# A change to a kernel

A Trainium2 kernel in raw Bass. Each change is traced through the code before it is run; then its result is given, and at the end why.

## The inputs

From the reference program:

~~~python
kernel_name = 'mk_metaformer_d4_conv_nhwc768_r4_90e6b5'
~~~

The reference program's inputs, by name, type and shape:

~~~text
x: float32 [1, 16, 16, 192]
L0_conv_wq: float32 [12, 16, 192]
L0_conv_bq: float32 [12, 16]
L0_conv_wk: float32 [12, 16, 192]
L0_conv_bk: float32 [12, 16]
L0_conv_wv: float32 [12, 16, 192]
L0_conv_bv: float32 [12, 16]
L0_conv_rel_pos_h: float32 [31, 16]
L0_conv_rel_pos_w: float32 [31, 16]
L0_conv_proj_w: float32 [192, 192]
L0_conv_proj_b: float32 [192]
L0_ffn_Wg: float32 [192, 8]
L0_ffn_W1: float32 [8, 192, 768]
L0_ffn_b1: float32 [8, 768]
L0_ffn_W2: float32 [8, 768, 192]
L0_ffn_b2: float32 [8, 192]
L1_conv_qkv_w: float32 [192, 576]
L1_conv_qkv_b: float32 [576]
L1_conv_proj_w: float32 [192, 192]
L1_conv_proj_b: float32 [192]
L1_conv_rel_pos_h: float32 [63, 16]
L1_conv_rel_pos_w: float32 [63, 16]
L1_ffn_Wr: float32 [192, 8]
L1_ffn_br: float32 [8]
L1_ffn_Wfc: float32 [8, 192, 768]
L1_ffn_bfc: float32 [8, 768]
L1_ffn_Wproj: float32 [8, 768, 192]
L1_ffn_bproj: float32 [8, 192]
L2_conv_qkv_w: float32 [192, 576]
L2_conv_qkv_b: float32 [576]
L2_conv_proj_w: float32 [192, 192]
L2_conv_proj_b: float32 [192]
L2_conv_rel_pos_h: float32 [63, 16]
L2_conv_rel_pos_w: float32 [63, 16]
L2_ffn_ln1_w: float32 [192]
L2_ffn_ln2_w: float32 [192]
L2_ffn_c_attn_w: float32 [576, 192]
L2_ffn_c_proj_w: float32 [192, 192]
L2_ffn_w_g: float32 [8, 192]
L2_ffn_c_fc: float32 [8, 192, 768]
L2_ffn_c_proj_e: float32 [8, 768, 192]
L3_conv_gate_w: float32 [8, 192]
L3_conv_w1: float32 [8, 768, 192]
L3_conv_b1: float32 [8, 768]
L3_conv_w2: float32 [8, 192, 768]
L3_conv_b2: float32 [8, 192]
L3_conv_ws1: float32 [768, 192]
L3_conv_bs1: float32 [768]
L3_conv_ws2: float32 [192, 768]
L3_conv_bs2: float32 [192]
L3_ffn_Wg_s: float32 [1, 192, 384]
L3_ffn_Wu_s: float32 [1, 192, 384]
L3_ffn_Wd_s: float32 [1, 384, 192]
L3_ffn_Wg_r: float32 [8, 192, 384]
L3_ffn_Wu_r: float32 [8, 192, 384]
L3_ffn_Wd_r: float32 [8, 384, 192]
L3_ffn_W_router: float32 [192, 8]
L3_ffn_expert_bias: float32 [8]
~~~

## The kernel

This version passes the check below. Parts that the changes do not touch are left out, as marked.

~~~python
from contextlib import ExitStack
import concourse.bass as bass
# ... lines 3 to 8 stand in the diff
AX = mybir.AxisListType
P = 128
SIDE = 16
T = SIDE * SIDE
TT = T // P
C = 192
KC = 2
CH = C // KC
CR = C - P
NH = 12
HD = C // NH
SLOT = 64
PAIRS = NH // 2
GROUPS = NH // 4
REL = 2 * SIDE - 1
RELS = 2 * REL
RELW = RELS * NH
RELH = RELW // KC
E = 8
# ... lines 28 to 32 left out
CONST = {}
_at = 0
for _name, _n in (("ident", P), ("earlier", P), ("ones", P), ("iota", E), ("onehot", TT * 2 * SIDE), ("rowhot", TT * SIDE), ("places", 64),
                  ("causal", P)):
    CONST[_name] = slice(_at, _at + _n)
    _at += _n
CONST_W = _at
ATTN = (dict(rel=True, eps=1e-6), dict(rel=True, eps=1e-6), dict(rel=True, eps=1e-6), dict(rel=False, eps=1e-5))
MOE = (
    dict(n=8, act="relu", b=True, rbias=False, over_all=True, cap=False, eps=1e-5),
    dict(n=8, act="gelu_tanh", b=True, rbias=True, over_all=False, cap=False, eps=1e-5),
    dict(n=8, act="gelu", b=False, rbias=False, over_all=False, cap=True, eps=1e-5),
    dict(n=9, act="gelu", b=True, rbias=False, over_all=False, cap=False, eps=1e-6),
    dict(n=9, act="glu", b=False, rbias=True, over_all=False, cap=False, eps=1e-5),
)
CHUNKS = 2 * HB
ROWS = (P, CR + 1)
SLOTS = 3 * T
EARLY = SLOTS - 2 * T
USED = SLOTS - 32
GROUP_KINDS = (("static",) * 2 + ("dynamic",) * 4, ("static",) * 2 + ("dynamic",) * 4, ("static",) * 4,
               ("shared",) * 2 + ("static",) * 2 + ("dynamic",) * 4, ("shared",) * 2 + ("static",) * 2 + ("dynamic",) * 4)
GROUP0 = [sum(len(kinds) for kinds in GROUP_KINDS[:m]) for m in range(6)]
SHARED = [kinds.count("shared") for kinds in GROUP_KINDS]
ROUTED = [len(kinds) - SHARED[m] for m, kinds in enumerate(GROUP_KINDS)]
ROUTED0 = [sum(ROUTED[:m]) for m in range(6)]
DYN0 = [sum(kinds.count("dynamic") for kinds in GROUP_KINDS[:m]) for m in range(6)]
OPEN = (0, 1, None, 2, 3)
BIAS = (0, 1, None, 2, None)
# ... lines 62 to 67 stand in the diff
LN_OF = {(kind, n): TT * (k + (2 if k >= BLOCKS.index(("attn", 3)) else 1)) for k, (kind, n) in enumerate(BLOCKS)}
def metaformer_kernel(nc, a, out):
    ctx = ExitStack()
    with ctx:
        def sb(name, shape, dt=F32):
            return ctx.enter_context(nc.sbuf_tensor(name, shape, dt))
        def sem(name):
            return ctx.enter_context(nc.semaphore(name))
        x = sb("x", [P, TT, C])
        tln = sb("tln", [P, TT, C])
        stats = {eps: sb(f"stats_{name}", [P, TT, 9]) for name, eps in (("a", 1e-6), ("b", 1e-5))}
        moments = sb("moments", [P, TT, 2])
        minus_half = sb("minus_half", [P, TT])
        rstd = sb("rstd", [P, TT])
        xn = sb("xn", [P, TT, C + 1])
        xT = sb("xT", [P, KC, T])
        consts = sb("consts", [P, CONST_W])
        ident = consts[:, CONST["ident"]]
# ... lines 86 to 122 left out
        disp = sb("disp", [P, TT, USED], F32R)
        xn_hi, xn_lo = sb("xn_hi", [P, TT, 2 * P], F32R), sb("xn_lo", [P, TT, 2 * P], F32R)
        hplace = sb("hplace", [P, 768])
        hT = sb("hT", [P, CHUNKS * P])
        yplace = sb("yplace", [P, C])
        ylast = sb("ylast", [P, C])
        combT = sb("combT", [P, 2, T])
        wr = sb("wr", [P, 5, KC, E])
        rbias = sb("rbias", [P, 2, TT, E])
        b1T = sb("b1T", [9 * CHUNKS, 3, P])
        lnw = sb("lnw", [CH, 2, KC])
        lnm = sb("lnm", [P, KC])
        later = sb("later", [P, SLOTS - EARLY])
        many = sb("many", [E, E])
        block_id = sb("block_id", [1, 16])
# ... lines 138 to 148 stand in the diff
        rden = sb("rden", [P, TT])
        place = sb("place", [P, TT, E])
        spot = sb("spot", [P, TT, E])
        spots = sb("spots", [P, 2, TT, E])
        spot1 = sb("spot1", [P, 2, TT])
        spot2 = sb("spot2", [P, TT])
        g2 = sb("g2", [P, TT])
        g21 = sb("g21", [P, TT])
        over = sb("over", [E, E])
        blocks = sb("blocks", [E, 1])
        begun = sb("begun", [1, 16, E])
        owner = sb("owner", [1, 16], U32)
        gates = sb("gates", [P, TT, E + 1])
        scratch = nc.dram_tensor("rel_scratch", [3, T, RELW], F32, kind="Internal").ap()
        b1_rows = nc.dram_tensor("b1_rows", [3, 9 * CHUNKS, P], F32, kind="Internal").ap()
        bank = [ctx.enter_context(nc.psum_tensor(f"bank{i}", [P, 512], F32)) for i in range(8)]
        B_QT0, B_QK, B_REL, B_V = (0, 2), (1, 2), (3, 4, 5, 6), (7, 5, 5, 5)
        B_KT, B_QT_FIRST, B_QT_SECOND, B_QT_REST = (0, 1, 2), 3, (0, 1), 4
# ... lines 167 to 173 stand in the diff
        mw_in = [sem(f"moe_small_in{i}") for i in range(5)]
        w1_in = [sem(f"expert_pair_w1_in{p}") for p in range(4)]
        w2_in = [sem(f"expert_pair_w2_in{p}") for p in range(4)]
        b1_in, b1_out, b1_row_in, lnm_in = sem("b1_in"), sem("b1_rows_out"), sem("b1_rows_in"), sem("lnm_in")
        sh_w1_in, sh_w2_in = sem("shared_w1_in"), sem("shared_w2_in")
        rel_out = [sem(f"rel_to_dram{t}") for t in range(TT)]
        rel_in = [sem(f"rel_from_dram{t}") for t in range(TT)]
        y_out = sem("result_out")
        dve_own, minus_half_ready = sem("dve_own"), sem("minus_half_ready")
        pool_ready, warm_ready = sem("pool_constants_ready"), sem("warm_up_operand_ready")
        kst_ready = sem("k_onehots_ready")
        var_ready, rstd_ready, xn_ready = sem("var_ready"), sem("rstd_ready"), sem("xn_ready")
        xT_psum, xT_act, xT_dve = sem("xT_psum"), sem("xT_act"), sem("xT_dve")
        qTs_psum, qTs_ready = sem("qTs_psum"), sem("qTs_ready")
        qk_psum, k_ready = sem("qk_psum"), sem("k_ready")
        rel_psum, rel_dve, rel_act = sem("rel_psum"), sem("rel_copied_dve"), sem("rel_copied_act")
        q_ready, q_rel_ready, q_clear = sem("q_ready"), sem("q_rel_ready"), sem("q_rel_cleared")
        q_rel_pool = sem("q_rel_ready_pool")
        kw_psum, kw_act, kw_dve = sem("keys_w_psum"), sem("keys_w_act"), sem("keys_w_dve")
        v_psum, v_ready = sem("v_psum"), sem("v_ready")
        kT_psum, kT_dve, kT_act = sem("kT_psum"), sem("kT_dve"), sem("kT_act")
        qT_psum, qT_dve, qT_act = sem("qT_psum"), sem("qT_dve"), sem("qT_act")
        s_psum, nmax_ready, exp_ready = sem("scores_psum"), sem("nmax_ready"), sem("exp_ready")
        rinv_ready, rwide_ready, scale_psum = sem("rinv_ready"), sem("rinv_widened"), sem("o_scales_psum")
        scale_ready = sem("o_scales_copied")
        pT_psum, pT_dve, pT_act = sem("pT_psum"), sem("pT_dve"), sem("pT_act")
        o_psum, o_ready = sem("o_psum"), sem("o_ready")
        proj_psum = sem("proj_psum")
        tables_ready, pad_ready, thirds_ready = sem("slot_tables_ready"), sem("weight_rows_cleared"), sem("lnm_cleared")
# ... lines 203 to 208 stand in the diff
        disp_ready, disp2_ready = sem("static_dispatch_ready"), sem("dynamic_dispatch_ready")
        part2_ready, comb1_ready = sem("dynamic_gate_parts_ready"), sem("dynamic_combine_half_ready")
        comb_ready, comb2_ready = sem("static_combine_ready"), sem("dynamic_combine_ready")
        xd_psum, xd_act, xd_dve = sem("static_tokens_psum"), sem("static_tokens_act"), sem("static_tokens_dve")
        xd2_psum, xd2_act, xd2_dve = sem("dynamic_tokens_psum"), sem("dynamic_tokens_act"), sem("dynamic_tokens_dve")
        w1c_act, w1c_pool, w1c_dve = sem("block_w1_copied_act"), sem("block_w1_copied_pool"), sem("block_w1_copied_dve")
        w2c_act, w2c_pool, w2c_dve = sem("block_w2_copied_act"), sem("block_w2_copied_pool"), sem("block_w2_copied_dve")
        hp_psum, hp_ready = sem("hidden_psum"), sem("hidden_ready")
        silu_ready, glu_ready = sem("silu_ready"), sem("glu_ready")
        hT_psum, hT_act, hT_dve = sem("hiddenT_psum"), sem("hiddenT_act"), sem("hiddenT_dve")
        combT_psum, combT_ready = sem("combT_psum"), sem("combT_ready")
        yp_psum, yp_ready, sum_psum = sem("group_out_psum"), sem("group_out_ready"), sem("sum_psum")
        sh_psum, acc_done = sem("shared_out_psum"), sem("result_ready")
        def ln_bank(t, rows):
            return bank[B_LN[t]][0:rows, 0:KC * P].rearrange("p (k n) -> p k n", k=KC)
# ... lines 224 to 269 left out
        def _(sp):
# ... lines 271 to 315 left out
            def load_small(m):
# ... lines 317 to 322 left out
                if MOE[m]["rbias"]:
                    for t in range(TT):
                        sp.dma_start(rbias[:, m // 4, t], a[f"M{m}_rbias"].partition_broadcast(P)).then_inc(mw_in[m], 16)
# ... lines 326 to 328 left out
            sp.dma_start(ident, a["consts"][:, CONST["ident"]]).then_inc(ident_in, 16)
            sp.dma_start(wqkv[0:CH, 0], a["A0_wqkv"]).then_inc(wqkv0_in, 16)
            load_attn(0)
            sp.dma_start(consts[:, P:], a["consts"][:, P:]).then_inc(c_in, 16)
# ... lines 333 to 337 left out
            for kind, n in BLOCKS:
                if kind == "attn":
# ... lines 340 to 417 left out
        def _(pool):
# ... lines 419 to 434 left out
            for t in range(TT):
                at = CONST["onehot"].start + t * 2 * SIDE
                oh = consts[:, at:at + 2 * SIDE].unsqueeze(1).broadcast_to([P, NH, 2 * SIDE])
                pool.tensor_copy(k_st[:, t, :, HD:HD + 2 * SIDE], oh).then_inc(kst_ready, 1)
                at = CONST["rowhot"].start + t * SIDE
                oh = consts[:, at:at + SIDE].unsqueeze(1).broadcast_to([P, NH, SIDE])
                pool.tensor_copy(q_st[:, t, :, HD + SIDE:HD + 2 * SIDE], oh).then_inc(kst_ready, 1)
            def attn(n):
# ... lines 443 to 453 left out
                for p in range(PAIRS):
# ... lines 455 to 459 left out
                    for h in range(2):
                        pool.tensor_copy(wide[:, h], rinv[:, p % 2, h].unsqueeze(2).broadcast_to([P, TT, 32])).then_inc(rwide_ready, 1)
            def slot_tables():
                for at in range(0, SLOTS - EARLY, CAP):
                    pool.tensor_scalar(later[:, at:at + CAP], consts[:, CONST["places"]], float(32 + at), None, ALU.add)\
# ... lines 465 to 467 left out
                pool.tensor_scalar(many[:, :], consts[0:E, CONST["iota"]], 32.0, None, ALU.mult).then_inc(tables_ready, 1)
                for k in range(4):
                    pool.wait_ge(tables_ready, tables + 1 + k)
                    pool.tensor_scalar(block_id[:, 4 * k:4 * k + 4], consts[0:1, CONST["iota"]][:, 0:4], 4.0, float(k), ALU.mult, ALU.add)\
                        .then_inc(tables_ready, 1)
            def moe(m):
# ... lines 474 to 477 left out
                for first, end in ends:
                    at = min(first, P)
                    ins = pool.tensor_tensor(xn_lo[:, :, first:end], xn[:, :, at:at + end - first], xn_hi[:, :, first:end].bitcast(F32), ALU.subtract)
# ... lines 481 to 483 left out
                for t in range(TT):
                    pool.wait_ge(disp_ready, TT * m + t + 1)
                    pool.tensor_tensor(comb[:, t, 0:places].rearrange("p (e c) -> p e c", e=E),
                                       disp[:, t, 0:places].bitcast(F32).rearrange("p (e c) -> p e c", e=E),
                                       gates[:, t, 0:E].unsqueeze(2).broadcast_to([P, E, width(m)]), ALU.mult)\
# ... lines 489 to 492 left out
                if MOE[m]["b"]:
                    n = MOE[m]["n"]
                    pool.wait_ge(tail_ready, 2 * OPEN[m] + 1)
                    pool.tensor_copy(comb[:, :, USED:USED + n], gates[:, :, 0:n]).then_inc(tail_ready, 1)
                pool.wait_ge(owner_ready, OPEN[m] + 1)
                _, ids = nc.values_load_multi_w_load_instructions(owner[0:1, 4:8], engines=[mybir.EngineType.Pool], min_val=0, max_val=E - 1)
                n1, n2 = w1_width(m), a[f"M{m}_w2"].shape[2]
                def w1_copy(d):
                    if d:
                        pool.wait_ge(hp_psum, 2 * (GROUP0[m] + SHARED[m] + STATIC_GROUPS + d))
                    else:
                        for p in range(4):
                            pool.wait_ge(w1_in[p], 16 * W1_LOADS[m])
                        pool.wait_ge(b1_row_in, 16 * (OPEN[m] + 1 if MOE[m]["b"] else 3))
                    pool.tensor_copy(sw1[:, 1, 0:n1], rw1[:, bass.ds(ids[d], 1), 0:n1].rearrange("p a n -> p (a n)")).then_inc(w1c_pool, 1)
                def w2_copy(d):
                    if d:
                        pool.wait_ge(yp_psum, ROUTED0[m] + STATIC_GROUPS + d)
                    else:
                        for p in range(4):
                            pool.wait_ge(w2_in[p], 16 * (m + 1))
                    pool.tensor_copy(sw2[:, 1, 0:n2], rw2[:, bass.ds(ids[d], 1), 0:n2].rearrange("p a n -> p (a n)")).then_inc(w2c_pool, 1)
                w1_copy(0)
                pool.wait_ge(part2_ready, OPEN[m] + 1)
                for t in range(TT):
                    part = comb[:, t, EARLY:USED]
                    pool.tensor_scalar(part, later[:, 0:USED - EARLY], spot1[:, 0, t:t + 1], g21[:, t:t + 1], ALU.is_equal, ALU.mult)\
                        .then_inc(comb1_ready, 1)
                w2_copy(0)
                for d in range(1, 4):
                    w1_copy(d)
# ... lines 524 to 529 stand in the diff
            for kind, n in BLOCKS:
                if kind == "attn":
                    if n == 3:
                        ln(nln)
                        nln += 1
                    if n > 0:
                        ln(nln)
                        nln += 1
                    attn(n)
                else:
                    ln(nln)
                    nln += 1
                    moe(n)
        @block.scalar
        def _(act):
            def x_transposed(k, weight):
                kind, n = BLOCKS[k]
# ... lines 547 to 556 left out
                ins.then_inc(xT_act, 1)
            def attn(n):
# ... lines 559 to 590 left out
                def exps(p, *heads):
                    for h in heads or range(2):
                        act.wait_ge(nmax_ready, 2 * (n * PAIRS + p) + h + 1)
                        for t in range(TT):
                            act.activation(probs[:, p % 2, h, t, 0:keys_of(n, t)], scores_bank(p, h)[:, t, 0:keys_of(n, t)], ACT.Exp,
                                           bias=nmax[:, p % 2, h, t:t + 1],
# ... lines 597 to 621 left out
                scales(2)
                if n == 0:
                    act.wait_ge(b1T_ready, 2)
                    act.dma_start(b1_rows[:, 0:E * CHUNKS].rearrange("i r n -> r i n"), b1T[0:E * CHUNKS]).then_inc(b1_out, 16)
                    act.dma_start(b1_rows[2, E * CHUNKS:], b1T[E * CHUNKS:, 2]).then_inc(b1_out, 16)
            def moe(m):
                cfg = MOE[m]
                glu, sh = cfg["act"] == "glu", SHARED[m]
                n1, n2 = w1_width(m), a[f"M{m}_w2"].shape[2]
                act.wait_ge(xn_ready, LN_OF[("moe", m)])
                if split_rows(m):
                    act.activation(xn_hi[:, :, 0:C], xn[:, :, 0:C], ACT.Copy)
                    act.activation(xn_hi[:, :, C:], xn[:, :, P:C], ACT.Copy).then_inc(xn_hi_ready, 1)
                else:
                    act.activation(xn_hi[:, :, 0:C + 1], xn[:, :, :], ACT.Copy).then_inc(xn_hi_ready, 1)
                if m == 0:
                    act.wait_ge(b1_out, 32)
                    act.wait_ge(pad_ready, E)
                    act.dma_start(rw1[CR:CR + 1, :, 768:2 * 768], b1_row(0, 0, E)).then_inc(b1_row_in, 16)
                act.wait_ge(negm_ready, m + 1)
                for t in range(TT):
                    act.activation(expl[:, t, :], logits[:, t, :], ACT.Exp, bias=nmax_l[:, t:t + 1]).then_inc(expl_ready, 1)
                def hidden(g):
                    at = GROUP0[m] + g
                    if glu:
                        act.wait_ge(hp_psum, 2 * at + 1)
                        if g:
                            act.wait_ge(glu_ready, g)
                        act.activation(silu_g, bank[B_HP[at % 2][0]][:, 0:HB * P], ACT.Silu).then_inc(silu_ready, 1)
                        return
                    for b in range(2):
                        act.wait_ge(hp_psum, 2 * at + b + 1)
                        if at and b:
                            act.wait_ge(hT_psum, 2 * at)
                        act.activation(hplace[:, b * 384:(b + 1) * 384], bank[B_HP[at % 2][b]][:, 0:384], FUNC[cfg["act"]])\
                            .then_inc(hp_ready, 1)
                def turned(g):
                    at = GROUP0[m] + g
                    for b in range(2 if g < sh and not glu else 1):
                        act.wait_ge(hT_psum, 2 * at + b + 1 if not glu else 2 * GROUP0[4] + g + 1)
                        act.activation(hT[:, b * 384:(b + 1) * 384], bank[B_HT[b]][:, 0:384], ACT.Copy).then_inc(hT_act, 1)
                def w1_copy(d):
                    if d:
                        act.wait_ge(hp_psum, 2 * (GROUP0[m] + sh + STATIC_GROUPS + d))
                    else:
                        for p in range(4):
                            act.wait_ge(w1_in[p], 16 * W1_LOADS[m])
                        act.wait_ge(b1_row_in, 16 * (OPEN[m] + 1 if cfg["b"] else 3))
# ... lines 670 to 681 left out
                slots = 2 * T if cfg["cap"] else T
                if cfg["cap"]:
                    act.activation(xdT[:, 0, 0:slots], bank[B_XD[0]][:, 0:slots], ACT.Copy, scale=lnm[:, 0:1]).then_inc(xd_act, 1)
# ... lines 685 to 690 left out
                act.activation(xdT[:, 0, 0:slots], bank[B_XD[0]][:, 0:slots], ACT.Copy).then_inc(xd_act, 1)
# ... lines 692 to 696 left out
                act.wait_ge(owner_ready, OPEN[m] + 1)
# ... lines 698 to 700 left out
                act.wait_ge(xd2_psum, 2 * OPEN[m] + 1)
                act.activation(xdT[:, 0, EARLY:USED], bank[B_XD[0]][:, 0:USED - EARLY], ACT.Copy).then_inc(xd2_act, 1)
# ... lines 703 to 707 left out
                    if g + 1 < ROUTED[m]:
                        hidden(sh + g + 1)
                    if 3 <= g + 2 < ROUTED[m]:
                        w1_copy(g)
                    if 3 <= g + 1 < ROUTED[m]:
                        w2_copy(g - 1)
            for k, (kind, n) in enumerate(BLOCKS):
                x_transposed(k, LN_WEIGHT.get((kind, n)))
                if kind == "attn":
                    attn(n)
                else:
                    moe(n)
        @block.tensor
        def _(pe):
            def columns(of, m, t, c):
# ... lines 723 to 729 stand in the diff
                    pe.wait_ge(xn_ready, 2 * n + t + 1)
                    for c in range(KC):
                        at, rows = (c * P, (P, CR + 1)[c]) if moe_next else (c * CH, CH)
                        if BLOCKS[k] == ("moe", 4) and c:
                            pe.matmul(bank[B_LN[t]][CR:P, P:2 * P], xn[:, t, P:C], ident, start=True, stop=True)
# ... lines 735 to 741 stand in the diff
            def attn(n, k):
                if n == 0:
                    pe.wait_ge(wqkv0_in, 16)
                else:
                    pe.wait_ge(aw_in[n], 96 if ATTN[n]["rel"] else 32)
                pe.wait_ge(xT_act, k + 1)
                pe.wait_ge(xT_dve, k + 1)
                if ATTN[n]["rel"]:
                    for h in range(KC):
                        for c in range(KC):
                            ins = pe.matmul(bank[B_QT0[h]][0:CH, 0:T], wqkv[0:CH, n % 2, c, h * CH:(h + 1) * CH],
                                            xT[0:CH, c, :], start=(c == 0), stop=(c == KC - 1))
                        ins.then_inc(qTs_psum, 1)
                def values(*tiles):
                    for t in tiles:
# ... lines 757 to 831 left out
                stay_warm((0, 1, 1, 0)[n], B_S[0][0])
# ... lines 833 to 835 left out
                def scores(p):
# ... lines 837 to 861 left out
                scores(0)
                scores(1)
# ... lines 864 to 910 left out
                stay_warm(3, B_PT[0])
                probs_transposed(0)
                scores(2)
                scores(3)
                probs_transposed(1)
                scales(0)
                scores(4)
# ... lines 918 to 920 left out
                scores(5)
# ... lines 922 to 925 left out
                project(0)
                scales(2)
                values_summed(2)
                project(1)
                project(2)
            def moe(m, k):
                cfg = MOE[m]
                glu, sh, w = cfg["act"] == "glu", SHARED[m], width(m)
                chunks = HB if glu else CHUNKS
                tail = bank[B_TAIL]
                sums = bank[B_SUM]
                opened = []
                slots = 2 * T if cfg["cap"] else T
                def into_sum(t):
                    opened.append(t)
# ... lines 941 to 964 stand in the diff
                              start=True, stop=True).then_inc(begun_psum, 1)
                def static_tokens():
                    if sh:
                        pe.wait_ge(glu_ready if glu else hp_ready, 1 if glu else 2 * GROUP0[m] + 2)
                    pe.wait_ge(xn_hi_ready, m + 1)
                    for t in range(TT):
                        pe.wait_ge(disp_ready, TT * m + t + 1)
                        for c in range(KC):
                            for q, part in enumerate((xn_hi, xn_lo)):
                                if t == 0 and c == 0 and q == 1:
                                    pe.wait_ge(xn_lo_ready, m + 1)
                                ins = pe.matmul(bank[B_XD[c]][0:rows_of(m, c), 0:slots], columns(part, m, t, c), disp[:, t, 0:slots],
                                                start=(t == 0 and q == 0), stop=(t == TT - 1 and q == 1))
                            if t == TT - 1:
                                ins.then_inc(xd_psum, 1)
                def dynamic_tokens():
                    pe.wait_ge(glu_ready if glu else hp_ready, sh + 1 if glu else 2 * (GROUP0[m] + sh) + 2)
                    for t in range(TT):
                        pe.wait_ge(disp2_ready, TT * OPEN[m] + t + 1)
                        for c in range(KC):
                            for q, part in enumerate((xn_hi, xn_lo)):
                                ins = pe.matmul(bank[B_XD[c]][0:rows_of(m, c), 0:USED - EARLY], columns(part, m, t, c), disp[:, t, EARLY:],
# ... lines 987 to 989 left out
                def used(r, n):
                    return n - 1 if r == ROUTED[m] - 1 and not cfg["cap"] else n
                def up(g):
# ... lines 993 to 998 left out
                    elif kind == "static":
                        if r == 0:
                            pe.wait_ge(xd_act, m + 1)
                            if not cfg["cap"]:
                                pe.wait_ge(b1_row_in, 16 * (OPEN[m] + 1 if cfg["b"] else 3))
                        for p in range(r * n // 2, (r + 1) * n // 2):
                            pe.wait_ge(w1_in[p], 16 * W1_LOADS[m])
                    else:
                        d = DYN0[m] + r - STATIC_GROUPS
                        if r == STATIC_GROUPS:
                            pe.wait_ge(xd2_act, OPEN[m] + 1)
                            pe.wait_ge(xd2_dve, OPEN[m] + 1)
                        pe.wait_ge(w1c_act, d + 1)
                        pe.wait_ge(w1c_pool, d + 1)
                        pe.wait_ge(w1c_dve, 2 * (d + 1) - OPEN[m] - (r == ROUTED[m] - 1))
# ... lines 1014 to 1053 left out
                def down(g):
# ... lines 1055 to 1061 left out
                    else:
# ... lines 1063 to 1065 left out
                        pe.wait_ge(w2c_dve, 2 * (d + 1) - OPEN[m] - (r == ROUTED[m] - 1))
                    for c in range(chunks):
# ... lines 1068 to 1076 left out
                        for i in range(used(r, n)):
# ... lines 1078 to 1080 left out
                            else:
                                weights = rw2[:, r * n + i, c * C:(c + 1) * C] if kind == "static" else sw2[:, i, c * C:(c + 1) * C]
                                ins = pe.matmul(tail[i * w:(i + 1) * w, YP], hT[:, c * P + i * w:c * P + (i + 1) * w], weights,
# ... lines 1084 to 1089 left out
                def turn_combine(r):
                    if r == 0:
                        pe.wait_ge(comb_ready, TT * (m + 1))
                    if r == STATIC_GROUPS and not cfg["cap"]:
                        pe.wait_ge(comb2_ready, TT * (OPEN[m] + 1))
                        pe.wait_ge(tail_ready, 2 * OPEN[m] + (2 if cfg["b"] else 1))
                    for t in range(TT):
                        pe.transpose(bank[B_HT[t]][:, CT], comb[:, t, r * P:(r + 1) * P], ident).then_inc(combT_psum, 1)
                def add(r):
                    last = r == ROUTED[m] - 1
                    pe.wait_ge(yp_ready, ROUTED0[m] + r + 1)
                    if last and cfg["b"]:
                        pe.wait_ge(b2_in, 16 * (OPEN[m] + 1))
                    for t in range(TT):
                        tokens = combT[:, r % 2, t * P:(t + 1) * P]
                        if last:
                            pe.matmul(bank[B_LAST[t]][:, 0:C], tokens, (yplace if cfg["cap"] else ylast)[:, :], start=True, stop=True).then_inc(sum_psum, 1)
                        else:
                            ins = pe.matmul(sums[:, t * C:(t + 1) * C], tokens, yplace[:, :], start=into_sum(t), stop=(r == ROUTED[m] - 2),
                                            skip_group_check=True)
                    if r == ROUTED[m] - 2:
                        ins.then_inc(sum_psum, 1)
                router()
                if sh:
                    up(0)
                    positions()
                    up(1)
                    static_tokens()
                    first_blocks()
                    for g in range(sh):
                        turn(g)
# ... lines 1121 to 1129 stand in the diff
                    up(0)
                    up(1)
                turn_combine(0)
                if not cfg["cap"]:
                    dynamic_tokens()
                for r in range(ROUTED[m]):
                    if r and r + 1 < ROUTED[m]:
                        up(sh + r + 1)
                    turn(sh + r)
                    if r:
                        add(r - 1)
                    down(sh + r)
                add(ROUTED[m] - 1)
            pe.wait_ge(warm_ready, 1)
            nln = 0
            for k, (kind, n) in enumerate(BLOCKS):
                if (kind, n) == ("attn", 3):
# ... lines 1147 to 1149 left out
                (attn if kind == "attn" else moe)(n, k)
        @block.vector
        def _(dve):
            own = [0]
            def then(ins):
                own[0] += 1
                ins.then_inc(dve_own, 1)
            def settle():
                dve.wait_ge(dve_own, own[0])
            def ln(n, src, eps, dst=xn, src_at=None, first=0, ones_column=None):
                for t in range(first, TT):
                    if src_at is not None:
                        dve.wait_ge(dve_own, src_at[t])
                    then(dve.bn_stats(stats[eps][:, t, 0:6], src[:, t, :]))
                settle()
                for t in range(TT):
                    dve.bn_aggr(moments[:, t, :], stats[eps][:, t, :]).then_inc(var_ready, 1)
                if ones_column is not None:
                    then(dve.memset(xn[:, :, C:], ones_column))
                    settle()
# ... lines 1170 to 1173 left out
            def x_transposed(k, weight):
                kind, n = BLOCKS[k]
# ... lines 1176 to 1185 left out
                ins.then_inc(xT_dve, 1)
            def attn(n):
# ... lines 1188 to 1190 left out
                if ATTN[n]["rel"]:
                    dve.wait_ge(aw_in[n], 96 if n else 80)
                    then(dve.tensor_scalar(bq4, bqkv[:, 0:C], scale, None, ALU.mult))
                    for h in range(KC):
                        dve.wait_ge(qTs_psum, KC * n + h + 1)
                        dve.tensor_scalar(qTs[:, h, :], bank[B_QT0[h]][0:CH, 0:T], bq_col[:, n, h:h + 1], None, ALU.add)\
                            .then_inc(qTs_ready, 1)
                    settle()
                if n == 0:
                    dve.wait_ge(pool_ready, 5)
                def values():
                    dve.wait_ge(v_psum, TT * (n + 1))
                    for t in range(TT):
                        vp = bank[B_V[n]][:, t * C:(t + 1) * C].rearrange(heads, h=NH)
                        if ATTN[n]["rel"]:
                            ins = dve.tensor_tensor(v_st[:, t, :, 0:HD], vp, bqkv[:, 2 * C:3 * C].rearrange(heads, h=NH), ALU.add)
# ... lines 1207 to 1210 left out
                def key(t):
                    dve.wait_ge(qk_psum, TT * n + t + 1)
                    kp = bank[B_QK[t]][:, C:2 * C].rearrange(heads, h=NH)
                    if ATTN[n]["rel"]:
                        ins = dve.tensor_tensor(k_st[:, t, :, 0:HD], kp, bqkv[:, C:2 * C].rearrange(heads, h=NH), ALU.add)
# ... lines 1216 to 1218 left out
                def query(t):
                    qp = bank[B_QK[t]][:, 0:C].rearrange(heads, h=NH)
                    if ATTN[n]["rel"]:
                        ins = dve.scalar_tensor_tensor(q_st[:, t, :, 0:HD], qp, scale, bq4.rearrange(heads, h=NH),
                                                       ALU.mult, ALU.add)
# ... lines 1224 to 1226 left out
                def biased():
                    for t in range(TT if ATTN[n]["rel"] else 0):
                        then(dve.tensor_tensor(xb[:, t, :], src[:, t, :], bproj[:, :], ALU.add))
                def keysT(b):
                    dve.wait_ge(kT_psum, 3 * n + b + 1)
                    first = SLOT if n == 0 else 0
                    last = SLOT + HD + SIDE if n == 0 else P
                    dve.tensor_copy(kT[first:last, 2 * b:2 * b + 2, :], bank[B_KT[b]][first:last, :].rearrange("p (a t) -> p a t", a=2))\
# ... lines 1235 to 1270 left out
                def row_max(p, *heads):
                    for h in heads or range(2):
                        dve.wait_ge(s_psum, 2 * (n * PAIRS + p) + h + 1)
                        if n == 3:
                            mask = consts[:, CONST["causal"]].unsqueeze(1).broadcast_to([P, TT, P])
                            own_keys = bank[B_S[p % 2][h]][:, 0:TT * (T - P) + TT * P].rearrange("p (a k) -> p a k", k=P)[:, 0:4:3]
                            then(dve.tensor_tensor(own_keys, own_keys, mask, ALU.add))
                            settle()
# ... lines 1279 to 1322 left out
                scaled(1)
                turned(5)
                scaled(2)
                settle()
                at = []
                for t in range(TT):
                    dve.wait_ge(proj_psum, TT * n + t + 1)
                    then(dve.tensor_tensor((tln if n == 3 else x)[:, t], bank[B_PROJ[t]][:, 0:C], (tln if n == 3 else xb)[:, t], ALU.add))
                    at.append(own[0])
                return at
            def moe(m):
                cfg = MOE[m]
                glu, sh, w, cap = cfg["act"] == "glu", SHARED[m], width(m), cfg["cap"]
                n1, n2 = w1_width(m), a[f"M{m}_w2"].shape[2]
                iota = consts[:, CONST["iota"]]
# ... lines 1338 to 1368 stand in the diff
                                              1.0, sel[:, :, :], ALU.add, ALU.mult))
                settle()
                for t in range(TT):
                    dve.tensor_tensor(disp[:, t, 0:w * E].rearrange("p (e c) -> p e c", e=E),
                                      consts[:, CONST["places"]][:, 0:w].unsqueeze(1).broadcast_to([P, E, w]),
                                      place[:, t, :].unsqueeze(2).broadcast_to([P, E, w]), ALU.is_equal).then_inc(disp_ready, 1)
# ... lines 1375 to 1381 stand in the diff
                    dve.wait_ge(expl_ready, 2 * (m + 1))
                    then(dve.tensor_tensor(chosen[:, :, :], expl[:, :, :], sel[:, :, :], ALU.mult))
                    settle()
                    then(dve.tensor_reduce(csum[:, :], chosen[:, :, :], AX.X, ALU.add))
                    if cfg["over_all"]:
                        then(dve.tensor_reduce(den[:, :], expl[:, :, :], AX.X, ALU.add))
                    settle()
                    then(dve.reciprocal(rden[:, :], (den if cfg["over_all"] else csum)[:, :]))
                    settle()
                    for t in range(TT):
                        ins = dve.tensor_scalar(gates[:, t, 0:E], chosen[:, t, :], rden[:, t:t + 1], None, ALU.mult)
                        if t == 0:
                            then(ins)
                    ins.then_inc(gates_ready, 1)
                    if not cap:
                        then(dve.scalar_tensor_tensor(g2[:, :], csum[:, :], 1.0, rden[:, :], ALU.subtract, ALU.mult))
                        then(dve.scalar_tensor_tensor(g21[:, :], csum[:, :], 2.0, rden[:, :], ALU.subtract, ALU.mult))
                def static_tokens():
                    dve.wait_ge(xd_psum, 2 * m + 2)
                    slots = 2 * T if cap else T
                    to, of = xdT[0:rows_of(m, 1), 1, 0:slots], bank[B_XD[1]][0:rows_of(m, 1), 0:slots]
# ... lines 1403 to 1406 left out
                def dynamic_dispatch():
                    dve.wait_ge(begun_psum, OPEN[m] + 1)
                    start = tail[:, RT + 40:RT + 40 + E]
                    then(dve.tensor_tensor(begun[:, :, 1:E], start[0:1, 1:E].unsqueeze(1).broadcast_to([1, 16, E - 1]),
                                           block_id[:, :].unsqueeze(2).broadcast_to([1, 16, E - 1]), ALU.is_le))
                    for t in range(TT):
                        then(dve.scalar_tensor_tensor(spot[:, t, :], start, 32.0, place[:, t, :], ALU.mult, ALU.add))
                    settle()
                    with nc.allow_low_precision(reason="whole numbers up to 7"):
                        dve.tensor_reduce(owner[:, :], begun[:, :, 1:E], AX.X, ALU.add).then_inc(owner_ready, 1)
                    then(dve.scalar_tensor_tensor(spots[:, 1], place[:, :, :], 33.0, spot[:, :, :], ALU.is_ge, ALU.mult))
                    settle()
                    then(dve.tensor_tensor(spots[:, 0], spots[:, 1], first[:, :, :], ALU.mult))
                    settle()
                    then(dve.tensor_reduce(spot1[:, :, :], spots[:, :, :, :], AX.X, ALU.add))
                    settle()
                    dve.tensor_tensor(spot2[:, :], spot1[:, 1], spot1[:, 0], ALU.subtract).then_inc(part2_ready, 1)
                    for t in range(TT):
                        then(dve.tensor_scalar(disp[:, t, EARLY:], later[:, 0:USED - EARLY], spot1[:, 0, t:t + 1], None, ALU.is_equal))
                    settle()
                    dve.wait_ge(part2_ready, OPEN[m] + 1)
                    for t in range(TT):
                        part = disp[:, t, EARLY:]
                        dve.scalar_tensor_tensor(part, later[:, 0:USED - EARLY], spot2[:, t:t + 1], part.bitcast(F32), ALU.is_equal, ALU.add)\
# ... lines 1431 to 1437 left out
                def w1_copy(d, i):
                    if d:
                        dve.wait_ge(hp_psum, 2 * (GROUP0[m] + sh + STATIC_GROUPS + d))
                    else:
                        for p in range(4):
                            dve.wait_ge(w1_in[p], 16 * W1_LOADS[m])
                        dve.wait_ge(b1_row_in, 16 * (OPEN[m] + 1 if cfg["b"] else 3))
# ... lines 1445 to 1460 left out
                def sums_so_far():
                    dve.wait_ge(sum_psum, SUMS_OF * m + 1)
                    then(dve.tensor_tensor(x[:, :, :], bank[B_SUM][:, 0:TT * C].rearrange("p (t c) -> p t c", t=TT), x[:, :, :], ALU.add))
                def group_out(r):
                    if r == ROUTED[m] - 1:
                        settle()
                        sums_so_far()
                    dve.wait_ge(yp_psum, ROUTED0[m] + r + 1)
                    if r == ROUTED[m] - 1 and not cap:
                        dve.tensor_copy(ylast[0:P - 32, :], tail[0:P - 32, YP]).then_inc(yp_ready, 1)
                    else:
                        dve.tensor_copy(yplace[:, :], tail[:, YP]).then_inc(yp_ready, 1)
                if cap:
                    gate()
                    static_tokens()
                    then(dve.tensor_tensor(x[:, :, :], x[:, :, :], tln[:, :, :], ALU.add))
# ... lines 1477 to 1482 left out
                else:
# ... lines 1484 to 1491 left out
                    dve.wait_ge(owner_ready, OPEN[m] + 1)
# ... lines 1493 to 1500 left out
                    dve.wait_ge(xd2_psum, 2 * OPEN[m] + 2)
                    dve.tensor_copy(xdT[0:rows_of(m, 1), 1, EARLY:USED], bank[B_XD[1]][0:rows_of(m, 1), 0:USED - EARLY]).then_inc(xd2_dve, 1)
# ... lines 1503 to 1509 left out
                    for t in range(TT):
                        part = comb[:, t, EARLY:USED]
                        dve.wait_ge(disp2_ready, TT * OPEN[m] + t + 1)
                        dve.wait_ge(comb1_ready, TT * OPEN[m] + t + 1)
# ... lines 1514 to 1531 left out
                settle()
                last = m == len(MOE) - 1
                for t in range(TT):
                    dve.wait_ge(sum_psum, SUMS_OF * m + 2 + t)
                    ins = dve.tensor_tensor(x[:, t, :], bank[B_LAST[t]][:, 0:C], x[:, t, :], ALU.add)
                    if last:
                        ins.then_inc(acc_done, 1)
                    else:
                        then(ins)
# ... lines 1541 to 1543 left out
            then(dve.memset(xn[:, :, C:], 1.0))
            for eps, part in stats.items():
                then(dve.memset(part[:, :, 6:8], 0.0))
                then(dve.memset(part[:, :, 8:9], C * eps))
            dve.wait_ge(x_in, 16)
            nln, at = 0, None
            for k, (kind, n) in enumerate(BLOCKS):
                if (kind, n) == ("attn", 3):
# ... lines 1552 to 1557 left out
                else:
                    ln(nln, x, (ATTN if kind == "attn" else MOE)[n]["eps"], src_at=at, ones_column=0.0 if (kind, n) == ("moe", 4) else None)
                nln += 1
                x_transposed(k, LN_WEIGHT.get((kind, n)))
                at = (attn if kind == "attn" else moe)(n)
def _layout(i):
# ... lines 1564 to 1573 left out
        both = np.concatenate([th[:REL], tw if n else tw[::-1]], 0).T
# ... lines 1575 to 1591 left out
    bias = [np.concatenate([i[f"L0_conv_b{n}"].reshape(C) for n in "qkv"]), i["L1_conv_qkv_b"], i["L2_conv_qkv_b"]]
    proj = [i["L0_conv_proj_w"].T, i["L1_conv_proj_w"], i["L2_conv_proj_w"], i["L2_ffn_c_proj_w"].T]
    for n in range(4):
        a[f"A{n}_wqkv"] = rows(qkv[n])
        a[f"A{n}_wproj"] = heads_padded(proj[n])
        if n < 3:
            a[f"A{n}_bqkv"] = bias[n]
            a[f"A{n}_bproj"] = i[f"L{n}_conv_proj_b"]
            a[f"A{n}_bq"] = np.ascontiguousarray(bias[n][:C].reshape(KC, CH).T)
# ... lines 1601 to 1619 left out
    c[:, CONST["ident"]] = np.eye(P)
    c[:, CONST["earlier"]] = np.triu(np.ones((P, P)), 1)
    c[:, CONST["ones"]] = 1.0
    c[:, CONST["iota"]] = np.arange(E)
    c[:, CONST["places"]] = np.arange(1, CAP + 1)
# ... lines 1625 to 1628 left out
    c[:, CONST["onehot"]] = hot.reshape(TT, P, 2 * SIDE).transpose(1, 0, 2).reshape(P, -1)
    row = (tok[:, None] // SIDE == np.arange(SIDE)).astype(np.float32)
    c[:, CONST["rowhot"]] = row.reshape(TT, P, SIDE).transpose(1, 0, 2).reshape(P, -1)
    c[:, CONST["causal"]] = np.where(tok[None, :P] > tok[:P, None], np.float32(NEG), np.float32(0.0))
    a["consts"] = c
# ... lines 1634 to 1649 left out
~~~

## The check

Each version is built for the chip and then run in the instruction-level simulator with its race detector on. The run must end, and the outputs must be finite and agree with the reference within bounds. A version can fail by a data race, a semaphore race, a deadlock, NaN or inf, wrong values, a read of memory that it has not written, or a refusal by the build. The simulator fills memory that was never written with NaN and refuses most reads of bytes that still belong to an earlier tile.

## Change 1, to the kernel above

~~~diff
--- before.py
+++ after.py
@@ -3,6 +3,7 @@
 from concourse import mybir
 F32 = mybir.dt.float32
 F32R = mybir.dt.float32r
+BF16 = mybir.dt.bfloat16
 U32 = mybir.dt.uint32
 ALU = mybir.AluOpType
 ACT = mybir.ActivationFunctionType
@@ -62,6 +63,7 @@
 W1_LOADS = (2, 4, 8, 10, 15)
 STATIC_GROUPS = 2
 SUMS_OF = 1 + TT
+WARM_LN, WARM_ROUTER = 4, 4
 FUNC = {"relu": ACT.Relu, "gelu_tanh": ACT.Gelu_apprx_tanh, "gelu": ACT.Gelu, "glu": ACT.Silu}
 BLOCKS = (("attn", 0), ("moe", 0), ("attn", 1), ("moe", 1), ("attn", 2), ("attn", 3), ("moe", 2), ("moe", 3), ("moe", 4))
 LN_WEIGHT = {("attn", 3): 0, ("moe", 2): 1}
@@ -138,11 +140,12 @@
         logits = sb("logits", [P, TT, E])
         top8 = sb("top8", [P, TT, 8])
         top_i = sb("top_i", [P, TT, 8], U32)
-        top_f = sb("top_f", [P, TT, 2])
         nmax_l = sb("nmax_l", [P, TT])
         expl = sb("expl", [P, TT, E])
-        first = sb("first", [P, TT, E])
-        sel = sb("sel", [P, TT, E])
+        hits = sb("hits", [P, TT, 2, E])
+        first = hits[:, :, 0]
+        sel = sb("sel", [P, TT, E], BF16)
+        counting = sb("counting", [P, 2, P], BF16)
         chosen = sb("chosen", [P, TT, E])
         den = sb("den", [P, TT])
         csum = sb("csum", [P, TT])
@@ -167,7 +170,7 @@
         B_S, B_PT, B_O, B_PROJ = ((6, 7), (0, 1)), (2, 3), (4, 5, 4), (6, 7)
         B_LN, B_WARM, B_B1T = (7, 6), 0, 5
         B_HP, B_HT, B_TAIL, B_SUM = ((0, 1), (2, 3)), (5, 6), 7, 4
-        B_XD, B_LAST = (0, 1), (2, 3)
+        B_XD, B_LAST, B_COUNT = (0, 1), (2, 3), 5
         YP, CT, RT = slice(0, C), slice(HB * P, 4 * P), C
         x_in, ident_in, c_in, wqkv0_in = sem("x_in"), sem("identity_in"), sem("consts_in"), sem("first_wqkv_in")
         aw_in = [sem(f"attn_weights_in{i}") for i in range(4)]
@@ -203,6 +206,7 @@
         b1T_psum, b1T_ready = sem("b1T_psum"), sem("b1T_ready")
         r_psum, negm_ready, expl_ready = sem("router_psum"), sem("neg_logit_max_ready"), sem("exp_logits_ready")
         sel_ready, pos_psum, gates_ready = sem("selection_ready"), sem("positions_psum"), sem("gates_ready")
+        counting_ready, count_psum = sem("counting_tables_ready"), sem("counts_psum")
         blocks_ready, begun_psum, owner_ready = sem("overflow_blocks_ready"), sem("first_blocks_psum"), sem("block_owners_ready")
         ylast_clear, b2_in, tail_ready = sem("last_rows_cleared"), sem("b2_in"), sem("gate_columns_ready")
         xn_hi_ready, xn_lo_ready = sem("xn_high_ready"), sem("xn_low_ready")
@@ -524,6 +528,8 @@
                     if d > 1:
                         w2_copy(d - 1)
                 w2_copy(3)
+            pool.tensor_copy(counting[:, 0], consts[:, CONST["earlier"]]).then_inc(counting_ready, 1)
+            pool.tensor_copy(counting[:, 1], consts[:, CONST["ones"]]).then_inc(counting_ready, 1)
             slot_tables()
             pool.wait_ge(tables_ready, 13)
             nln = 1
@@ -723,7 +729,7 @@
                 return of[:, t, c * P:c * P + rows_of(m, c)]
             def x_transposed(k, n):
                 moe_next = BLOCKS[k][0] == "moe"
-                stay_warm(13 if BLOCKS[k] == ("attn", 3) else 5)
+                stay_warm(13 if BLOCKS[k] == ("attn", 3) else 5 if not moe_next or BLOCKS[k][1] > 2 else WARM_LN)
                 if k == 0:
                     pe.wait_ge(ident_in, 16)
                 for t in range(TT):
@@ -735,7 +741,8 @@
                             rows = CR
                         ins = pe.transpose(bank[B_LN[t]][0:rows, c * P:(c + 1) * P], xn[:, t, at:at + rows], ident)
                     ins.then_inc(xT_psum, 1)
-                stay_warm(2 if moe_next else 1)
+                if not moe_next:
+                    stay_warm(1)
             def stay_warm(times, b=B_WARM):
                 for _ in range(times):
                     pe.matmul(bank[b][:, 0:T], warm[:, 0:P], warm[:, :], start=True, stop=True)
@@ -941,24 +948,28 @@
                     return len(opened) == 1
                 def router():
                     pe.wait_ge(mw_in[m], {0: 16, 1: 48, 2: 48, 3: 16, 4: 48}[m])
-                    pe.wait_ge(xT_act, k + 1)
-                    pe.wait_ge(xT_dve, k + 1)
                     for t in range(TT):
+                        if t == 0:
+                            pe.wait_ge(xT_act, k + 1)
+                        else:
+                            pe.wait_ge(xT_dve, k + 1)
                         for c in range(KC):
                             rows = (P, CR)[c]
                             ins = pe.matmul(tail[:, RT + t * E:RT + (t + 1) * E], xT[0:rows, c, t * P:(t + 1) * P],
                                             wr[0:rows, m, c, :], start=(c == 0), stop=(c == KC - 1))
                     ins.then_inc(r_psum, 1)
                 def positions():
+                    if m == 0:
+                        pe.wait_ge(counting_ready, 2)
                     pe.wait_ge(sel_ready, m + 1)
-                    earlier, ones = consts[:, CONST["earlier"]], consts[:, CONST["ones"]]
+                    earlier, ones = counting[:, 0], counting[:, 1]
                     pe.matmul(tail[:, RT + 16:RT + 16 + E], earlier, sel[:, 0, :], start=True, stop=True)
                     pe.matmul(tail[:, RT + 16 + E:RT + 16 + 2 * E], ones, sel[:, 0, :], start=True, stop=False)
-                    ins = pe.matmul(tail[:, RT + 16 + E:RT + 16 + 2 * E], earlier, sel[:, 1, :], start=False, stop=True)
+                    pe.matmul(tail[:, RT + 16 + E:RT + 16 + 2 * E], earlier, sel[:, 1, :], start=False, stop=True).then_inc(pos_psum, 1)
                     if not cfg["cap"]:
                         for t in range(TT):
-                            ins = pe.matmul(tail[0:E, RT + 32:RT + 33], sel[:, t, :], ones[:, 0:1], start=(t == 0), stop=(t == TT - 1))
-                    ins.then_inc(pos_psum, 1)
+                            ins = pe.matmul(bank[B_COUNT][0:E, 0:1], sel[:, t, :], ones[:, 0:1], start=(t == 0), stop=(t == TT - 1))
+                        ins.then_inc(count_psum, 1)
                 def first_blocks():
                     pe.wait_ge(blocks_ready, OPEN[m] + 1)
                     pe.matmul(tail[:, RT + 40:RT + 40 + E], blocks[:, 0:1].broadcast_to([E, P]), consts[0:E, CONST["earlier"]][:, 0:E],
@@ -1121,9 +1132,9 @@
                         up(sh + g)
                         down(g)
                 else:
-                    stay_warm(5)
+                    stay_warm(WARM_ROUTER)
                     positions()
-                    stay_warm(2)
+                    stay_warm(1)
                     static_tokens()
                     if not cfg["cap"]:
                         first_blocks()
@@ -1338,31 +1349,25 @@
                 tail = bank[B_TAIL]
                 dve.wait_ge(r_psum, m + 1)
                 lp = tail[:, RT:RT + TT * E].rearrange("p (t e) -> p t e", t=TT)
+                scores = lp
                 if cfg["rbias"]:
                     dve.wait_ge(mw_in[m], 48)
                     then(dve.tensor_tensor(logits[:, :, :], lp, rbias[:, m // 4], ALU.add))
-                else:
+                    settle()
+                    scores = logits
+                for t in range(TT):
+                    then(dve.max(top8[:, t, :], scores[:, t, :]))
+                if not cfg["rbias"]:
                     then(dve.tensor_copy(logits[:, :, :], lp))
-                settle()
-                for t in range(TT):
-                    then(dve.max(top8[:, t, :], logits[:, t, :]))
                 settle()
                 dve.tensor_scalar(nmax_l[:, :], top8[:, :, 0], -1.0, None, ALU.mult).then_inc(negm_ready, 1)
                 for t in range(TT):
                     then(dve.max_index(top_i[:, t, :], top8[:, t, :], logits[:, t, :]))
                 settle()
-                then(dve.tensor_copy(top_f[:, :, :], top_i[:, :, 0:2]))
+                then(dve.tensor_tensor(hits[:, :, :, :], iota.unsqueeze(1).unsqueeze(1).broadcast_to([P, TT, 2, E]),
+                                       top_i[:, :, 0:2].unsqueeze(3).broadcast_to([P, TT, 2, E]), ALU.is_equal))
                 settle()
-                for t in range(TT):
-                    then(dve.tensor_scalar(first[:, t, :], iota, top_f[:, t, 0:1], None, ALU.is_equal))
-                settle()
-                for t in range(TT):
-                    ins = dve.scalar_tensor_tensor(sel[:, t, :], iota, top_f[:, t, 1:2], first[:, t, :], ALU.is_equal, ALU.add)
-                    if t:
-                        ins.then_inc(sel_ready, 1)
-                    else:
-                        then(ins)
-                settle()
+                dve.tensor_tensor(sel[:, :, :], hits[:, :, 0], hits[:, :, 1], ALU.add).then_inc(sel_ready, 1)
                 dve.wait_ge(sel_ready, m + 1)
                 dve.wait_ge(pos_psum, m + 1)
                 then(dve.scalar_tensor_tensor(place[:, :, :], tail[:, RT + 16:RT + 16 + TT * E].rearrange("p (t e) -> p t e", t=TT),
@@ -1375,7 +1380,8 @@
                 def overflow():
                     if m == 0:
                         dve.wait_ge(tables_ready, 13)
-                    then(dve.tensor_scalar(over[:, 1:E], many[:, 1:E], tail[0:E, RT + 32:RT + 33], None, ALU.is_lt))
+                    dve.wait_ge(count_psum, OPEN[m] + 1)
+                    then(dve.tensor_scalar(over[:, 1:E], many[:, 1:E], bank[B_COUNT][0:E, 0:1], None, ALU.is_lt))
                     settle()
                     dve.tensor_reduce(blocks[:, :], over[:, 1:E], AX.X, ALU.add).then_inc(blocks_ready, 1)
                 def gate():
~~~

### Trace

1. The hunks in order.
 - `BF16` and `WARM_LN, WARM_ROUTER = 4, 4`: names only.
 - `top_f` goes. `hits` [P,2,2,8] F32 arrives, `first` becomes a view of it, `sel` becomes BF16, and `counting` [P,2,128] BF16 arrives.
 - `B_COUNT` = bank 5. Semaphores `counting_ready` and `count_psum` are added.
 - Pool: two copies from `consts` into `counting`.
 - PE `x_transposed`: fewer warm matmuls on bank 0.
 - PE `router`: the `xT_act` wait stands before t=0, the `xT_dve` wait before t=1.
 - PE `positions`: bf16 operands. `pos_psum` moves to the third matmul, and counts go to bank 5 with `count_psum`.
 - PE non-shared branch: fewer warm matmuls.
 - DVE selection: `max` may read PSUM; `hits` and `sel` are formed by one operation each.
 - DVE `overflow`: waits on `count_psum` and reads bank 5.

2. Space. `top_f` gives back 16 bytes and `sel` 32; `hits` adds 64 over the old `first`, and `counting` adds 512. That is +528 bytes per partition. Other allocations are left out, so the total cannot be formed, and the growth is small.

3. Is `counting` written before PE reads it? Pool runs `pool.tensor_copy(counting[:, 0], consts[:, CONST["earlier"]]).then_inc(counting_ready, 1)` and the `ones` twin, giving 2. PE runs `if m == 0: pe.wait_ge(counting_ready, 2)`. Later calls follow on the same queue and nothing writes the tables again. The source comes from `sp.dma_start(consts[:, P:], ...)`, one load that also carries `onehot`, which Pool reads earlier in its stream. The Pool wait on that load is in left-out lines, but the `onehot` copies above need the same one. Pool meets no new wait here.

4. Does `hits` build and count correctly? `iota` goes [P,8] to [P,1,1,8] to [P,2,2,8], with steps 0,0,1. `top_i[:, :, 0:2].unsqueeze(3)` has steps 8,1,0. The output is contiguous. Each has three free dimensions, and the Trainium skill's page on DVE operands names three 3-D patterns for tensor_tensor. The partition count is a separate field, so three free dimensions fit. The inputs are F32 and U32; the VectorE page says integers are converted to FP32 and exact below 2^24, and indices are 0 to 7. For t=1 the second index lands in `hits[:, 1, 1]`. Both inputs start at partition 0.

5. Are there stale reads in the DVE chain? Without `rbias` the order is `max` t=0, `max` t=1, `tensor_copy(logits, lp)`, `settle()`, then `nmax_l` and `max_index`. Neither `max` reads `logits`, and the settle covers all three before use. `lp` is the only PSUM tensor input of each. With `rbias` (m=1 and 4), the add into `logits` is followed by its own `settle()` before `max`. ACT reads `logits` after `negm_ready`, which follows the settle in both cases. After `max_index` comes a settle, then `hits`, a settle, then `sel`.

6. `sel` as BF16. It holds 0 or 1 (the top two indices differ), exact in bf16. `dve.tensor_tensor(sel..., ALU.add).then_inc(sel_ready, 1)` is elementwise, with no accumulation. Then `dve.wait_ge(sel_ready, m + 1)` orders DVE's own reading in `place` and `chosen`. Increments: one per block before and now, so m=4 waits for 5 and gets 5. The overwrite in the next block follows the old PE reads: `pos_psum`, and for open blocks `count_psum`, were already waited for by DVE.

7. Matmul operands. The pairs are `earlier` with `sel`, `ones` with `sel`, and `sel` with `ones[:, 0:1]`, all bf16 against bf16 into F32 PSUM. The sums are at most 256 in fp32. The accumulating pair is issued back to back in one region with start True then False, so nothing clears its bits in between.

8. Bank 5 conflicts. Who used it before? The attention output, the values, `B_B1T` and the `B_HT` transposes. A positions call follows `sel_ready`, which follows the router, the transposes and `xn_ready`. That hangs on x, hence on projection or on the last sums, and those depend on the earlier bank 5 evacuations. For m=0 the `b1T` copy lines are left out; ACT waits for `b1T_ready` before dumping `b1T`, and `xn_hi` comes after that on ACT. If DVE makes the copy, as ACT's wait suggests, it precedes `sel` in DVE order.

9. Who writes bank 5 next? For m=0: `positions()`, `static_tokens()` (banks 0, 1), `first_blocks()` with `pe.wait_ge(blocks_ready, OPEN[m] + 1)`, and only then `turn_combine(0)` and `turn`. `blocks_ready` comes from a reduce after the settle that closes the `over` read. For m=3 and 4: `up(0)`, `positions()`, `up(1)`, `static_tokens()`, `first_blocks()`, then `turn(g)`. The same wait covers them. For m=2 no count is issued.

10. `count_psum` values: m=0,1,3,4 give 1,2,3,4, and `OPEN[m] + 1` is 1,2,3,4. `overflow` uses `OPEN`, None only for m=2, whose visible cap branch calls `gate()` directly. The new early `pos_psum` lets DVE read bank 7 while PE writes bank 5, which are different banks. PE's next write to bank 7 is in `first_blocks`, held by `blocks_ready`, after `place` settles.

11. Router split. At t=0 only `xT_act` is awaited, then PE reads `xT[..., 0:128]` and writes bank 7. Does ACT own tile 0? The copy lines of both engines are left out. `ln_bank(t, rows)` gives a whole tile with both chunks, and `xT_psum` is incremented once per tile, which fits one engine per bank. With ACT on tile 0, `B_LN[0]` = 7 is released exactly by `xT_act`, and DVE still reads bank 6, a different bank. The reverse assignment would race. The t=1 trip has both waits, and later `xT` readers follow it on PE.

12. Warm matmuls. The reductions leave no wait behind: `stay_warm` contains only matmuls on bank 0. Correctness does not hang on their number.

13. Forecast. The riskiest new access is the t=0 router read with only `xT_act` awaited; the per-tile `ln_bank` and `xT_psum` support it, though the copies are unseen. The bank 5 count is closed by `blocks_ready`. No printed line shows a fault, so a pass is expected.

Verdict before the run: it passes the check (chance of passing: 83 in 100).

### Result

The version passed the check.

## Why change 1 passed

A near version failed with a data race:

~~~text
PsumBankConflict: PSUM bank conflict (core 0): Activation READ(bank7) and the earlier DVE READ(bank7) both use PSUM bank 7, partitions 0-31, and nothing orders them: the earlier instruction is DVE instruction #77 and engine Activation is only synchronized with DVE instructions through #75.
Prior Instruction I-4920 : DVE MaxIndex out=[dt.uint32@top_i_set+8:[[16, 128], [1, 8]]] in=[dt.float32@top8_set+8:[[16, 128], [1, 8]], dt.float32@bank7_set+200:[[512, 128], [1, 8]]]  update:S[dve_own]++1
[cut]
~~~

From that version to this one:

~~~diff
--- before.py
+++ after.py
@@ -645,8 +645,7 @@
                     act.wait_ge(pad_ready, E)
                     act.dma_start(rw1[CR:CR + 1, :, 768:2 * 768], b1_row(0, 0, E)).then_inc(b1_row_in, 16)
-                scores = logits if cfg["rbias"] else bank[B_TAIL][:, RT:RT + TT * E].rearrange("p (t e) -> p t e", t=TT)
                 act.wait_ge(negm_ready, m + 1)
                 for t in range(TT):
-                    act.activation(expl[:, t, :], scores[:, t, :], ACT.Exp, bias=nmax_l[:, t:t + 1]).then_inc(expl_ready, 1)
+                    act.activation(expl[:, t, :], logits[:, t, :], ACT.Exp, bias=nmax_l[:, t:t + 1]).then_inc(expl_ready, 1)
                 def hidden(g):
                     at = GROUP0[m] + g
@@ -963,5 +962,4 @@
                     if m == 0:
                         pe.wait_ge(counting_ready, 2)
-                    pe.wait_ge(expl_ready, TT * (m + 1))
                     pe.wait_ge(sel_ready, m + 1)
                     earlier, ones = counting[:, 0], counting[:, 1]
@@ -1360,8 +1358,10 @@
                 for t in range(TT):
                     then(dve.max(top8[:, t, :], scores[:, t, :]))
+                if not cfg["rbias"]:
+                    then(dve.tensor_copy(logits[:, :, :], lp))
                 settle()
                 dve.tensor_scalar(nmax_l[:, :], top8[:, :, 0], -1.0, None, ALU.mult).then_inc(negm_ready, 1)
                 for t in range(TT):
-                    then(dve.max_index(top_i[:, t, :], top8[:, t, :], scores[:, t, :]))
+                    then(dve.max_index(top_i[:, t, :], top8[:, t, :], logits[:, t, :]))
                 settle()
                 then(dve.tensor_tensor(hits[:, :, :, :], iota.unsqueeze(1).unsqueeze(1).broadcast_to([P, TT, 2, E]),
~~~

The easiest place to break was bank 7 after the router. Change 1 lets `dve.max` read the PSUM scores directly when there is no `rbias`, so the bank stays in use by DVE later than before.

What keeps it right is `then(dve.tensor_copy(logits[:, :, :], lp))` before `settle()`. Only after that does the `nmax_l` instruction increment `negm_ready`. From there `max_index` reads `logits`, and ACT's `Exp` reads `logits[:, t, :]`, both in SBUF. DVE's router reads of bank 7 are therefore finished before ACT is released, and `Exp` does not touch the bank.

The near version had no such copy without `rbias`. Its `max_index` and its `Exp` both read the bank, and `negm_ready` is incremented before `max_index`. The message fits: `bank7_set+200` is `RT` 192 plus 8, so #77 is `max_index` for t=1. ACT was synchronised only through #75, which is likely the `nmax_l` instruction. The Activation side's id is cut; it is likely an `Exp`.

The rule is in the message and agrees with the Trainium skill's PSUM page: two engines reading one bank and quadrant at once collide, reads against reads included. By that page the near version would be at risk on a chip too (not run).

The trace in hindsight. The forecast was right. Step 5 came closest to the deciding point: it has ACT and `max_index` using `logits` after the settle. It treated this as a stale-read question only, and no step asked whether ACT and DVE could read bank 7 together.

Step 12 is false in "`stay_warm` contains only matmuls on bank 0": the body uses `bank[b]`, and other calls pass `B_S[0][0]` (6) and `B_PT[0]` (2). The calls the change alters do use bank 0.

Step 8's list of earlier bank 5 users leaves out `B_REL`, which includes 5.

Steps 8 and 11 rested on left-out lines: who copies `b1T`, and which engine evacuates tile 0. The pass shows the simulator found no race there; it settles nothing about the chip.

To carry over. When a change lets an engine read router scores straight from PSUM, list every engine that reads that bank and check that a semaphore separates even two readers, or that a copy to SBUF takes one of them off the bank.
